# A change to a kernel

A Trainium2 kernel in Tile for eight cores. Each change is traced through the code before it is run; then its result is given, and at the end why.

## The inputs

From the reference program:

~~~python
kernel_name = 'mk_xattn_ffn_d1_seqx_r4_6f6e0c'
~~~

The reference program's inputs, by name, type and shape, before any split over the cores:

~~~text
x: bfloat16 [8, 512, 512]
ctx_512: bfloat16 [8, 1601, 128]
L0_xattn_Wq: bfloat16 [512, 512]
L0_xattn_Wkv_expand: bfloat16 [1024, 128]
L0_xattn_Wout: bfloat16 [512, 512]
L0_ffn_router_w: bfloat16 [4096, 512]
L0_ffn_router_b: bfloat16 [4096]
L0_ffn_expert_w: bfloat16 [8, 512, 512]
L0_ffn_expert_b: bfloat16 [8, 512]
~~~

## The kernel

This version passes the check below.

~~~python
import concourse.bass as bass
from concourse import mybir
from concourse.masks import make_identity
BF = mybir.dt.bfloat16
F32 = mybir.dt.float32
ACT = mybir.ActivationFunctionType
ALU = mybir.AluOpType
PSUM = bass.MemoryType.PSUM
P = 128
EPS = 1e-5
SCALE = 32.0 ** -0.5
GROUP = [list(range(8))]
WARM = 6
LB = 6
XB = (0.0, 0.0)
class Plan:
    def __init__(self):
        self.ops, self.last_w, self.readers = [], {}, {}
    def op(self, eng, dur, fn, r=(), w=(), bias=0.0, lat=0.17):
        i = len(self.ops)
        deps = set()
        for k in r:
            if k in self.last_w:
                deps.add(self.last_w[k])
            self.readers.setdefault(k, []).append(i)
        for k in w:
            if k in self.last_w:
                deps.add(self.last_w[k])
            deps.update(self.readers.pop(k, ()))
            self.last_w[k] = i
        deps.discard(i)
        tiles = []
        for k in list(r) + list(w):
            b = k[0] if isinstance(k, tuple) else k
            if isinstance(b, Slot) and b not in tiles:
                tiles.append(b)
                b.left += 1
        self.ops.append((eng, dur, fn, deps, tiles, bias, lat))
    def schedule(self):
        ops = self.ops
        n = len(ops)
        succ = [[] for _ in range(n)]
        need = [0] * n
        for i, o in enumerate(ops):
            need[i] = len(o[3])
            for d in o[3]:
                succ[d].append(i)
        rank = [0.0] * n
        for i in range(n - 1, -1, -1):
            t = max((rank[j] for j in succ[i]), default=0.0)
            rank[i] = t + ops[i][1] + ops[i][6]
        prio = [rank[i] + ops[i][5] for i in range(n)]
        ready = [0.0] * n
        free = {}
        avail = {}
        for i in range(n):
            if need[i] == 0:
                avail.setdefault(ops[i][0], []).append(i)
        order, start = [], [0.0] * n
        seq = {}
        left = {}
        endt = {}
        count = 0
        while count < n:
            best = None
            for e, lst in avail.items():
                f = free.get(e, 0.0)
                cand = []
                for i in lst:
                    t = max(f, ready[i])
                    ok = True
                    for b in ops[i][4]:
                        if b not in seq_no(self):
                            q = seq.setdefault(b.tag, [])
                            if len(q) >= b.bufs:
                                old = q[len(q) - b.bufs]
                                if left.get(old, old.left) > 0:
                                    ok = False
                                    break
                                t = max(t, endt[old] + 0.17)
                    if ok:
                        cand.append((t, i))
                if not cand:
                    continue
                t0 = min(c[0] for c in cand)
                pick = max((c for c in cand if c[0] <= t0 + 0.02), key=lambda c: (prio[c[1]], -c[1]))
                if best is None or pick[0] < best[0]:
                    best = (pick[0], pick[1], e)
            if best is None:
                for e, lst in avail.items():
                    for i in lst:
                        print(e, [(b.args[3], b.tag, b in seq_no(self), [(x.args[3], left.get(x, x.left)) for x in seq[b.tag]][-3:]) for b in ops[i][4]])
            t, i, e = best
            eng, dur, fn, deps, tiles, bias, lat = ops[i]
            start[i] = t
            free[e] = t + dur
            for b in tiles:
                if b not in seq_no(self):
                    seq_no(self).add(b)
                    seq[b.tag].append(b)
                left[b] = left.get(b, b.left) - 1
                endt[b] = max(endt.get(b, 0.0), t + dur + lat)
            avail[e].remove(i)
            for j in succ[i]:
                need[j] -= 1
                same = ops[j][0] == e
                ready[j] = max(ready[j], t + dur + ((0.06 if same and e != "PE" else 0.0) if same else lat))
                if need[j] == 0:
                    avail.setdefault(ops[j][0], []).append(j)
            order.append(i)
            count += 1
        order.sort(key=lambda i: (start[i], i))
        self.start = start
        self.order = order
        return max(start[i] + ops[i][1] for i in range(n))
def seq_no(plan):
    if not hasattr(plan, "_placed"):
        plan._placed = set()
    return plan._placed
class Slot:
    def __init__(self, pool, shape, dtype, name, tag, bufs=1):
        self.args = (pool, shape, dtype, name, tag, bufs)
        self.tag, self.bufs, self.left, self.tile = tag, bufs, 0, None
    def __getitem__(self, k):
        return self.get()[k]
    def get(self):
        if self.tile is None:
            pool, shape, dtype, name, tag, bufs = self.args
            self.tile = pool.tile(shape, dtype, name=name, tag=tag, bufs=bufs)
        return self.tile
def input_shard_spec():
    eight = ("core_a", "core_b", "hbm")
    return {"x": (eight, None, None), "ctx_512": (eight, None, None)}
def kernel(tc, ins, outs):
    nc = tc.nc
    out = outs[0]
    x, ctx = ins["x"], ins["ctx_512"]
    wq, wkv, wout = ins["L0_xattn_Wq"], ins["L0_xattn_Wkv_expand"], ins["L0_xattn_Wout"]
    rw, rb = ins["L0_ffn_router_w"], ins["L0_ffn_router_b"]
    ew, eb = ins["L0_ffn_expert_w"], ins["L0_ffn_expert_b"]
    ewf = ew.rearrange("e o h -> (e o) h")
    E = mybir.EngineType
    pl = Plan()
    op = pl.op
    with (
        tc.tile_pool(name="const", bufs=1) as cp,
        tc.tile_pool(name="work", bufs=1) as wp,
        tc.tile_pool(name="psum", bufs=1, space=PSUM) as pp,
        tc.manual_schedule(engines={E.PE, E.Activation, E.DVE, E.Pool, E.SP}),
    ):
        V, G, A, T = nc.vector, nc.gpsimd, nc.scalar, nc.tensor
        SY = nc.sync
        def load(dur, fn, w):
            op("DMA", dur, fn, w=w, lat=2.0)
        x_sb = cp.tile([P, 4, 512], BF, name="x_sb")
        wqT = Slot(cp, [P, 4, 512], BF, "wqT", "k0")
        ctxT = cp.tile([P, 1, 512], BF, name="ctxT")
        wkvT = cp.tile([P, 1, 1024], BF, name="wkvT")
        woutT = cp.tile([P, 4, 512], BF, name="woutT")
        rb_bf = cp.tile([P, 4, 8], BF, name="rb_bf")
        rw_all = cp.tile([P, 4, 4, 1024], BF, name="rw_all", tag="big32")
        eb_sb = cp.tile([P, 512], BF, name="eb_sb")
        ewT = [cp.tile([P, 4, 1024], BF, name=f"ewT{c}") for c in range(4)]
        op("DMA", 2.5, lambda: None, w=["dma0"], lat=0.0)
        for t in range(2):
            load(0.4, lambda t=t: A.dma_start(out=x_sb[:, t], in_=x[0, t * P:(t + 1) * P, :]), [("x", t)])
        load(0.45, lambda: SY.dma_start_transpose(out=ctxT[:], in_=ctx[0, 0:512, :]), ["ctxT"])
        load(1.8, lambda: SY.dma_start_transpose(out=wqT[:], in_=wq[:, :]), [(wqT, 0)])
        load(0.9, lambda: SY.dma_start_transpose(out=wkvT[:], in_=wkv[:, :]), ["wkvT"])
        load(0.8, lambda: A.dma_start(out=x_sb[:, 2:4], in_=x[0, 2 * P:4 * P, :].rearrange("(t p) h -> p t h", p=P)),
             [("x", 2), ("x", 3)])
        load(0.25, lambda: A.dma_start(out=rb_bf[:], in_=rb.rearrange("(c p e) -> p c e", c=4, p=P)), ["rb_bf"])
        load(1.8, lambda: SY.dma_start_transpose(out=woutT[:], in_=wout[:, :]), ["woutT"])
        for c in range(4):
            load(3.86, lambda c=c: SY.dma_start_transpose(out=rw_all[:, c], in_=rw[c * 1024:(c + 1) * 1024, :]), [("rw", c)])
        op("Pool", 0.45, lambda: G.memset(eb_sb[:], 0.0), w=["eb"], bias=500)
        def ld_eb():
            for g in range(2):
                SY.dma_start(out=eb_sb[:].rearrange("(j r) o -> j r o", r=32)[:, g, :], in_=eb[4 * g:4 * g + 4, :])
        op("DMA", 0.1, ld_eb, r=[("rw", 3)], w=["eb"], lat=2.0)
        for c in range(4):
            load(3.86, lambda c=c: SY.dma_start_transpose(out=ewT[c][:], in_=ewf[c * 1024:(c + 1) * 1024, :]), [("ew", c)])
        ident = cp.tile([P, P], BF, name="ident")
        op("Pool", 0.6, lambda: make_identity(nc, ident[:]), w=["ident"], bias=400)
        mhalf = cp.tile([P, 2], F32, name="mhalf")
        op("Pool", 0.03, lambda: G.memset(mhalf[:], -0.5), w=["mhalf"], bias=300)
        v = cp.tile([P, 4, 16, 33], BF, name="v")
        op("Pool", 0.28, lambda: G.memset(v[:, :, :, 32:33], 1.0), w=["vones"])
        onecol = [cp.tile([P, 32], BF, name=f"onecol{g}") for g in range(2)]
        for g in range(2):
            op("Pool", 0.06, lambda g=g: (G.memset(onecol[g][:], 0.0), G.memset(onecol[g][:, g:g + 1], 0.5)), w=["onecol"])
        rbias = cp.tile([P, 4, 8], F32, name="rbias")
        op("Pool", 0.15, lambda: G.tensor_copy(out=rbias[:], in_=rb_bf[:]), r=["rb_bf"], w=["rbias"])
        sel = cp.tile([P, 8, P], BF, name="sel")
        def mk_sel():
            G.memset(sel[:], 0.0)
            for e in range(8):
                r = 32 * (e % 4) + e // 4
                G.affine_select(out=sel[:, e], in_=sel[:, e], pattern=[[0, P]], compare_op=ALU.not_equal,
                                fill=1.0, base=-r, channel_multiplier=1)
        op("Pool", 2.8, mk_sel, w=["sel"], bias=-1000)
        warm = cp.tile([P, 512], BF, name="warm")
        op("DVE", 0.27, lambda: V.memset(warm[:], 0.0), w=["warm"], bias=1000)
        def sc_tile(name):
            return Slot(pp, [P, 2, 512], F32, name, "sc", 2)
        def rt_tile(shape, dt, name):
            return Slot(pp, shape, dt, name, "rt", 2)
        def ms_tile(shape, dt, name):
            return Slot(pp, shape, dt, name, "ms", 1)
        wps = sc_tile("wps")
        for _ in range(WARM):
            op("PE", 0.43, lambda: T.matmul(wps[:, 0], lhsT=warm[:, 0:P], rhs=warm[:], start=True, stop=True),
               r=["warm"], w=[(wps, 0)], bias=1000)
        def ln_stats(src, key):
            mv = wp.tile([P, 2], F32, name="bnmv", tag=f"mv{key}")
            rs = wp.tile([P, 1], F32, name="bnrs", tag=f"rs{key}")
            st = wp.tile([P, 6], F32, name="bnst", tag=f"st{key}")
            def f():
                V.bn_stats(out=st[:], in_=src)
                V.bn_aggr(out=mv[:], in_=st[:])
                V.tensor_scalar(out=rs[:], in0=mv[:, 1:2], scalar1=EPS, scalar2=None, op0=ALU.add)
            op("DVE", 1.0, f, r=[key], w=[("mv", key), ("rs", key)])
            op("Pool", 0.51, lambda: G.tensor_tensor(out=rs[:], in0=rs[:], in1=mhalf[:, 0:1], op=ALU.pow), r=["mhalf"], w=[("rs", key)])
            return mv, rs
        def ln_apply(dst, src, mv, rs):
            V.tensor_scalar(out=dst, in0=src, scalar1=mv[:, 0:1], scalar2=rs[:, 0:1], op0=ALU.subtract, op1=ALU.mult)
        xnT = Slot(cp, [P, 4, 512], BF, "xnT", "k4")
        qT = Slot(cp, [P, 4, 512], BF, "qT", "k1")
        kT = Slot(cp, [P, 4, 512], BF, "kT", "k2")
        an = Slot(cp, [P, 4, 512], BF, "an", "k3")
        x1 = cp.tile([P, 4, 512], F32, name="x1")
        hT = cp.tile([P, 4, 512], BF, name="hT")
        def norm(half):
            cold = 1.65 if half == 0 else 1.0
            for t in (2 * half, 2 * half + 1):
                xn = Slot(wp, [P, 512], BF, "xn", "xn", 4)
                mv, rs = ln_stats(x_sb[:, t], ("x", t))
                op("DVE", 0.32, lambda t=t, xn=xn, mv=mv, rs=rs: ln_apply(xn[:], x_sb[:, t], mv, rs),
                   r=[("x", t), ("mv", ("x", t)), ("rs", ("x", t))], w=[(xn, 0)])
                ps = rt_tile([P, 4, P], BF, "mmT")
                def tr(ps=ps, xn=xn):
                    for c in range(4):
                        T.transpose(ps[:, c], xn[:, c * P:(c + 1) * P], ident[:])
                op("PE", 0.26 * cold, tr, r=[(xn, 0), "ident"], w=[(ps, 0)], lat=0.2)
                op("ACT" if (half == 0 and t == 0) else "DVE", 0.34,
                   lambda t=t, ps=ps, a=(half == 0 and t == 0): (A.copy if a else V.tensor_copy)(out=xnT[:, :, t * P:(t + 1) * P], in_=ps[:]),
                   r=[(ps, 0)], w=[(xnT, t)])
            qs = slice(half * 256, half * 256 + 256)
            for c2 in range(2):
                ps = rt_tile([P, 2, 256], F32, "mmq")
                def mm(ps=ps, c2=c2):
                    for i in range(2):
                        c = 2 * c2 + i
                        for h in range(4):
                            T.matmul(ps[:, i], lhsT=wqT[:, h, c * P:(c + 1) * P], rhs=xnT[:, h, qs], start=h == 0, stop=h == 3)
                op("PE", 1.05 * cold, mm, r=[(wqT, 0), (xnT, 2 * half), (xnT, 2 * half + 1)], w=[(ps, 0)], lat=0.2)
                a = half == 0 and c2 == 0
                op("ACT" if a else "DVE", 0.5 if a else 0.6,
                   lambda ps=ps, c2=c2, a=a: (A.copy if a else V.tensor_copy)(out=qT[:, 2 * c2:2 * c2 + 2, qs], in_=ps[:]),
                   r=[(ps, 0)], w=[(qT, half, 2 * c2), (qT, half, 2 * c2 + 1)])
        def k_proj(c2):
            ps = sc_tile("mmk")
            def mm():
                for i in range(2):
                    c = 2 * c2 + i
                    T.matmul(ps[:, i], lhsT=wkvT[:, 0, c * P:(c + 1) * P], rhs=ctxT[:, 0, :], start=True, stop=True)
            op("PE", 0.8, mm, r=["wkvT", "ctxT"], w=[(ps, 0)], lat=0.2)
            op("ACT", 0.9, lambda: A.copy(out=kT[:, 2 * c2:2 * c2 + 2], in_=ps[:]), r=[(ps, 0)], w=[(kT, 2 * c2), (kT, 2 * c2 + 1)])
        def v_proj(k2):
            ps = sc_tile("mmv")
            def mm():
                for i in range(2):
                    k = 2 * k2 + i
                    T.matmul(ps[:, i], lhsT=ctxT[:, 0, k * P:(k + 1) * P], rhs=wkvT[:, 0, 512:1024], start=True, stop=True)
            op("PE", 0.7, mm, r=["wkvT", "ctxT"], w=[(ps, 0)], lat=0.2)
            op("DVE", 1.13, lambda: V.tensor_copy(out=v[:, 2 * k2:2 * k2 + 2, :, 0:32], in_=ps[:].rearrange("p i (h d) -> p i h d", h=16)),
               r=[(ps, 0), "vones"], w=[("v", k2)])
        def attention(half):
            q0 = half * 256
            rounds = [[(0, q0, 256), (1, q0, 256)]] if half else []
            rounds.append([(2 * half, q0, 256), (2 * half + 1, q0 + P, P)])
            for c in range(4):
                pts = {}
                used = []
                for rd in rounds:
                    n = sum(r[2] for r in rd)
                    for pr in range(2):
                        ps = sc_tile("sc")
                        def mm(ps=ps, rd=rd, pr=pr, c=c):
                            off = 0
                            for (kt, qs, qn) in rd:
                                for j in range(2):
                                    b = 32 * (2 * pr + j)
                                    T.matmul(ps[:, j, off:off + qn], lhsT=kT[b:b + 32, c, kt * P:(kt + 1) * P],
                                             rhs=qT[b:b + 32, c, qs:qs + qn], start=True, stop=True)
                                off += qn
                        op("PE", 0.33, mm, r=[(kT, c), (qT, half, c)], w=[(ps, 0)], lat=0.2, bias=-4 * c)
                        pt = Slot(wp, [P, 2, 512], BF, "pt", "pt", 6)
                        op("ACT", 0.07 + 2 * n * 0.00083, lambda ps=ps, pt=pt, n=n: A.activation(
                            out=pt[:, :, 0:n], in_=ps[:, :, 0:n], func=ACT.Exp, scale=SCALE), r=[(ps, 0)], w=[(pt, 0)], bias=-4 * c)
                        if rd is rounds[-1]:
                            def msk(pt=pt):
                                dg = pt[:, :, 0:512].rearrange("p j (b q) -> p j b q", q=256)[:, :, :, 0:P]
                                G.affine_select(out=dg, in_=dg, pattern=[[0, 2], [0, 2], [1, P]], compare_op=ALU.is_ge,
                                                fill=0.0, base=0, channel_multiplier=-1)
                            op("Pool", 0.58, msk, w=[(pt, 0)], bias=-4 * c)
                        used.append((pt, 0))
                        off = 0
                        for (kt, qs, qn) in rd:
                            for s in range(qn // P):
                                qt = (qs - q0) // P + s
                                for j in range(2):
                                    pts.setdefault((qt, 2 * pr + j), []).append((kt, pt, j, off + s * P))
                            off += qn
                po = Slot(pp, [P, 2, 4, 33], F32, "po", "po", 1)
                def pv(po=po, pts=pts, c=c):
                    for qt in range(2):
                        for j in range(4):
                            lst = pts[(qt, j)]
                            for i, (kt, pt, jj, o) in enumerate(lst):
                                T.matmul(po[:, qt, j, :], lhsT=pt[:, jj, o:o + P], rhs=v[:, kt, 4 * c + j, :],
                                         start=i == 0, stop=i == len(lst) - 1)
                op("PE", 0.8 if half else 0.34, pv, r=used + [("v", k) for k in range(half + 1)], w=[(po, 0)], lat=0.2)
                def fin(po=po, c=c):
                    rc = wp.tile([P, 2, 4, 1], F32, name="rc", tag="rc", bufs=2)
                    V.reciprocal(out=rc[:], in_=po[:, :, :, 32:33])
                    V.tensor_tensor(
                        out=an[:, 2 * half:2 * half + 2, c * P:(c + 1) * P].rearrange("p t (j d) -> p t j d", d=32),
                        in0=po[:, :, :, 0:32], in1=rc[:].to_broadcast([P, 2, 4, 32]), op=ALU.mult)
                op("DVE", 0.6, fin, r=[(po, 0)], w=[(an, half, c)])
        def tail(half):
            for t in (2 * half, 2 * half + 1):
                ps = ms_tile([P, 4, P], BF, "mmT")
                def tr(ps=ps, t=t):
                    for c in range(4):
                        T.transpose(ps[:, c], an[:, t, c * P:(c + 1) * P], ident[:])
                op("PE", 0.3, tr, r=[(an, half, c) for c in range(4)], w=[(ps, 0)], lat=0.2)
                aT = Slot(wp, [P, 4, P], BF, "aT", "aT", 2)
                op("ACT", 0.48, lambda ps=ps, aT=aT: A.copy(out=aT[:], in_=ps[:]), r=[(ps, 0)], w=[(aT, 0)])
                ps2 = rt_tile([P, 512], F32, "mmo")
                def mm(ps2=ps2, aT=aT):
                    for c in range(4):
                        T.matmul(ps2[:], lhsT=aT[:, c], rhs=woutT[:, c], start=c == 0, stop=c == 3)
                op("PE", 1.05, mm, r=[(aT, 0), "woutT"], w=[(ps2, 0)], lat=0.2)
                op("DVE", 0.6, lambda ps2=ps2, t=t: V.tensor_tensor(out=x1[:, t], in0=ps2[:], in1=x_sb[:, t], op=ALU.add),
                   r=[(ps2, 0), ("x", t)], w=[("x1", t)])
                mv, rs = ln_stats(x1[:, t], ("x1", t))
                hn = Slot(wp, [P, 512], BF, "hn", "hn", 2)
                op("DVE", 0.46, lambda t=t, hn=hn, mv=mv, rs=rs: ln_apply(hn[:], x1[:, t], mv, rs),
                   r=[("x1", t), ("mv", ("x1", t)), ("rs", ("x1", t))], w=[(hn, 0)])
                ps3 = ms_tile([P, 4, P], BF, "mmT")
                def tr3(ps3=ps3, hn=hn):
                    for c in range(4):
                        T.transpose(ps3[:, c], hn[:, c * P:(c + 1) * P], ident[:])
                op("PE", 0.26, tr3, r=[(hn, 0)], w=[(ps3, 0)], lat=0.2)
                op("DVE", 0.34, lambda t=t, ps3=ps3: V.tensor_copy(out=hT[:, :, t * P:(t + 1) * P], in_=ps3[:]),
                   r=[(ps3, 0)], w=[("hT", t)])
        def router(half, pc):
            qs = slice(half * 256, half * 256 + 256)
            for oc in range(4):
                L = Slot(wp, [P, 8, 256], BF, "L", "L", LB)
                mk = Slot(wp, [P, 8, 256], BF, "mk", "mk", LB)
                for ep in range(4):
                    ps = rt_tile([P, 2, 256], F32, "mmr")
                    def mm(ps=ps, oc=oc, ep=ep):
                        wv = rw_all[:, oc].rearrange("p h (o e) -> p h o e", e=8)
                        for i in range(2):
                            for h in range(4):
                                T.matmul(ps[:, i], lhsT=wv[:, h, :, 2 * ep + i], rhs=hT[:, h, qs], start=h == 0, stop=h == 3)
                    op("PE", 1.06, mm, r=[("rw", oc), ("hT", 2 * half), ("hT", 2 * half + 1)], w=[(ps, 0)], lat=0.2)
                    def ev(ps=ps, oc=oc, ep=ep, L=L):
                        for i in range(2):
                            e = 2 * ep + i
                            A.activation(out=L[:, e], in_=ps[:, i], func=ACT.Identity, bias=rbias[:, oc, e:e + 1])
                    op("ACT", 0.72, ev, r=[(ps, 0), "rbias"], w=[(L, ep // 2)])
                st = {}
                def top0(L=L, st=st):
                    a4 = wp.tile([P, 4, 256], BF, name="a4", tag="a4")
                    b4 = wp.tile([P, 4, 256], BF, name="b4", tag="b4")
                    V.tensor_tensor(out=a4[:], in0=L[:, 0:4], in1=L[:, 4:8], op=ALU.max)
                    V.tensor_tensor(out=b4[:], in0=L[:, 0:4], in1=L[:, 4:8], op=ALU.min)
                    m, lo = a4, b4
                    for w in (2, 1):
                        hi2 = wp.tile([P, w, 256], BF, name=f"hi{w}", tag=f"hi{w}")
                        t2 = wp.tile([P, w, 256], BF, name=f"t{w}", tag=f"t{w}")
                        u2 = wp.tile([P, w, 256], BF, name=f"u{w}", tag=f"u{w}")
                        lo2 = wp.tile([P, w, 256], BF, name=f"lo{w}", tag=f"lo{w}")
                        V.tensor_tensor(out=hi2[:], in0=m[:, 0:w], in1=m[:, w:2 * w], op=ALU.max)
                        V.tensor_tensor(out=t2[:], in0=m[:, 0:w], in1=m[:, w:2 * w], op=ALU.min)
                        V.tensor_tensor(out=u2[:], in0=lo[:, 0:w], in1=lo[:, w:2 * w], op=ALU.max)
                        V.tensor_tensor(out=lo2[:], in0=t2[:], in1=u2[:], op=ALU.max)
                        m, lo = hi2, lo2
                    s = wp.tile([P, 1, 256], BF, name="s", tag="s", bufs=2)
                    V.tensor_tensor(out=s[:], in0=m[:], in1=lo[:], op=ALU.add)
                    V.tensor_scalar(out=s[:], in0=s[:], scalar1=0.5, scalar2=None, op0=ALU.mult)
                    st["s"], st["lo"] = s, lo
                op("DVE", 3.9, top0, r=[(L, 0), (L, 1)], w=["top", (st_key := ("st", half, oc))])
                for g in range(2):
                    es = slice(4 * g, 4 * g + 4)
                    op("DVE", 0.62, lambda es=es, L=L, mk=mk, st=st: V.tensor_tensor(
                        out=mk[:, es], in0=L[:, es], in1=st["lo"][:].to_broadcast([P, 4, 256]), op=ALU.is_ge),
                       r=[(L, g), st_key], w=[(mk, g), ("topd", g)])
                    pl.readers.setdefault("top", []).append(len(pl.ops) - 1)
                    op("Pool", 2.07, lambda es=es, L=L, st=st: G.tensor_tensor(
                        out=L[:, es], in0=L[:, es], in1=st["s"][:].to_broadcast([P, 4, 256]), op=ALU.subtract),
                       r=[st_key], w=[(L, g)])
                    op("ACT", 0.92, lambda es=es, L=L: A.activation(out=L[:, es], in_=L[:, es], func=ACT.Tanh), w=[(L, g)])
                    op("DVE", 0.62, lambda es=es, L=L, mk=mk: V.tensor_tensor(
                        out=L[:, es], in0=L[:, es], in1=mk[:, es], op=ALU.mult), r=[(mk, g)], w=[(L, g)])
                    def cs(oc=oc, g=g, L=L, mk=mk):
                        for i, src in enumerate((mk, L)):
                            for j in range(4):
                                T.matmul(pc[32 * j:32 * j + 32, :], lhsT=onecol[g][:], rhs=src[:, 4 * g + j, :],
                                         start=oc == 0 and i == 0 and g == 0, stop=oc == 3 and i == 1 and g == 1)
                    op("PE", 0.4, cs, r=[(mk, g), (L, g), "onecol"] + [(an, 1, c) for c in range(4)], w=[(pc, 0)], lat=0.2)
        def expert(half, pc):
            qs = slice(half * 256, half * 256 + 256)
            csb = Slot(wp, [P, 256], BF, "csb", "csb", 2)
            op("DVE", 0.33, lambda: V.tensor_copy(out=csb[:], in_=pc[:]), r=[(pc, 0)], w=[(csb, 0)])
            y = sc_tile("y")
            for t in range(2):
                op("PE", 0.26, lambda t=t: T.matmul(y[:, t], lhsT=csb[:, t * P:(t + 1) * P], rhs=eb_sb[:], start=True, stop=False),
                   r=[(csb, 0), "eb"], w=[(y, t)], lat=0.2)
            chs = []
            for ep in range(4):
                ch = Slot(cp, [P, 2, 4, 256], BF, "ch", f"k{ep}")
                chs.append(ch)
                ps = ms_tile([P, 2, 256], F32, "cbp")
                def bc(ps=ps, ep=ep):
                    for i in range(2):
                        T.matmul(ps[:, i], lhsT=sel[:, 2 * ep + i], rhs=csb[:], start=True, stop=True)
                op("PE", 0.27, bc, r=[(csb, 0), "sel"], w=[(ps, 0)], lat=0.2)
                cb = Slot(wp, [P, 2, 256], BF, "cb", "cb", 2)
                op("ACT", 0.48, lambda ps=ps, cb=cb: A.copy(out=cb[:], in_=ps[:]), r=[(ps, 0)], w=[(cb, 0)])
                for i in range(2):
                    op("DVE", 0.6, lambda i=i, ch=ch, cb=cb: V.tensor_tensor(
                        out=ch[:, i], in0=hT[:, :, qs], in1=cb[:, i:i + 1].to_broadcast([P, 4, 256]), op=ALU.mult),
                       r=[(cb, 0), ("hT", 2 * half), ("hT", 2 * half + 1)], w=[(ch, i)])
            for t in range(2):
                for ep in range(4):
                    for i in range(2):
                        def mm(ch=chs[ep], ep=ep, i=i, t=t):
                            for h in range(4):
                                T.matmul(y[:, t], lhsT=ch[:, i, h, t * P:(t + 1) * P], rhs=ewT[ep][:, h, i * 512:i * 512 + 512],
                                         start=False, stop=ep == 3 and i == 1 and h == 3)
                        op("PE", 1.05, mm, r=[(chs[ep], i), ("ew", ep)], w=[(y, t)], lat=0.2, bias=XB[half])
                g = 2 * half + t
                op("DVE", 0.6, lambda t=t, g=g: V.tensor_tensor(out=yo[:, g], in0=y[:, t], in1=x1[:, g], op=ALU.add),
                   r=[(y, t), ("x1", g)], w=[(yo, g)])
                op("OUT", 3.0, lambda: None, r=[(yo, g)], w=[("ev", g)], lat=2.0)
                op("OUT", 3.1, lambda: None, r=[("ev", g)], w=[("out", g)], lat=2.0)
        yo = Slot(cp, [P, 4, 512], BF, "yo", "k4")
        norm(0)
        k_proj(0)
        v_proj(0)
        k_proj(1)
        attention(0)
        norm(1)
        v_proj(1)
        tail(0)
        attention(1)
        tail(1)
        pcs = [Slot(pp, [P, 256], F32, "pc", "po", 1) for _ in range(2)]
        router(0, pcs[0])
        router(1, pcs[1])
        expert(0, pcs[0])
        expert(1, pcs[1])
        print('MODEL', pl.schedule())
        for i in pl.order:
            pl.ops[i][2]()
        yo = yo.get()
        every = cp.tile([P, 4, 8, 512], BF, name="every", tag="big32")
        with tc.collective(replica_groups=GROUP, shared_outs=[every[:]], sems=4) as cc:
            for t in range(4):
                inc = cc.remote_dma_broadcast_einops(every[:, t], yo[:, t], remote_sem=cc.sems[t],
                                                     repeat="R p f -> S p R f")
                cc.wait_inc(cc.sems[t], inc, acquire=[every[:, t]])
        for t in range(4):
            SY.dma_start(out=out[:, t * P:(t + 1) * P, :].rearrange("r p o -> p r o"), in_=every[:, t])
~~~

## The check

Each version is built for the chip and then run in the instruction-level simulator with its race detector on. The run must end, and the outputs must be finite and agree with the reference within bounds. A version can fail by a data race, a semaphore race, a deadlock, NaN or inf, wrong values, a read of memory that it has not written, or a refusal by the build. The simulator fills memory that was never written with NaN and refuses most reads of bytes that still belong to an earlier tile. Tile gives a tile its slot at its first write; tiles of one tag take their slots in the order in which the code first writes them, while other ready work may be reordered; a deadlock over slots is found when the kernel is built.

## Change 1, to the kernel above

~~~diff
--- before.py
+++ after.py
@@ -12,12 +12,39 @@
 GROUP = [list(range(8))]
 WARM = 6
 LB = 6
-XB = (0.0, 0.0)
+BIAS = {
+    'a0ACT': 110.6, 'a0DVE': 292.0, 'a0PE': 213.2, 'a0Pool': 23.8, 'a1ACT': 134.1, 'a1DVE': -178.3, 'a1PE':
+    -296.3, 'a1Pool': -361.1, 'kvACT': -54.2, 'kvDVE': 420.6, 'kvPE': 353.4, 'n0DVE': -20.7, 'n0PE': 31.9,
+    'n0Pool': 86.1, 'n1DVE': -229.5, 'n1PE': -592.7, 'n1Pool': 17.2, 'r0ACT': -420.3, 'r0DVE': -408.1, 'r0PE':
+    -470.8, 'r0Pool': -870.1, 'r1ACT': -215.3, 'r1DVE': 72.0, 'r1PE': -261.6, 'r1Pool': -68.1, 't0ACT': 309.7,
+    't0DVE': 73.6, 't0PE': 664.5, 't0Pool': 898.6, 't1ACT': 699.4, 't1DVE': 241.1, 't1PE': 212.2, 't1Pool':
+    624.6, 'v1DVE': 516.7, 'v1PE': 258.2, 'x0ACT': -588.7, 'x0DVE': 142.7, 'x0PE': 146.3, 'x1ACT': 288.8,
+    'x1DVE': 115.8, 'x1PE': -190.3, 'y0DVE': -399.9, 'y0OUT': -279.8, 'y0PE': -284.9, 'y1DVE': -835.6,
+    'y1OUT': -601.3, 'y1PE': -644.3
+}
+PICK = {
+    'kv8': 'ACT', 'kv9': 'DVE', 'n01': 'Pool', 'n04': 'ACT', 'n110': 'Pool', 'n111': 'ACT', 'n115': 'ACT',
+    'r025': 'DVE', 'r026': 'DVE', 'r030': 'Pool', 'r032': 'Pool', 'r038': 'Pool', 'r040': 'Pool', 'r042':
+    'DVE', 'r045': 'DVE', 'r046': 'Pool', 'r048': 'Pool', 'r053': 'DVE', 'r054': 'Pool', 'r055': 'DVE',
+    'r163': 'DVE', 'r164': 'Pool', 'r171': 'DVE', 'r184': 'DVE', 'r187': 'DVE', 'r188': 'Pool', 't017': 'DVE',
+    't018': 'ACT', 't122': 'ACT', 't124': 'ACT', 'x089': 'ACT', 'x091': 'Pool', 'x094': 'Pool', 'x095':
+    'Pool', 'x1103': 'DVE', 'x1104': 'Pool', 'x1106': 'DVE', 'x1108': 'Pool', 'x1110': 'Pool', 'x1112': 'DVE',
+    'x1114': 'Pool'
+}
 class Plan:
     def __init__(self):
         self.ops, self.last_w, self.readers = [], {}, {}
+        self.label = ""
+        self.lab = []
+        self.flex, self.nflex = {}, 0
     def op(self, eng, dur, fn, r=(), w=(), bias=0.0, lat=0.17):
         i = len(self.ops)
+        if isinstance(eng, dict):
+            self.nflex += 1
+            tag = f"{self.label}{self.nflex}"
+            self.flex[tag] = (i, eng, fn)
+            pick = PICK.get(tag, next(iter(eng)))
+            dur, fn, eng = eng[pick], (lambda g=fn, e=pick: g(e)), pick
         deps = set()
         for k in r:
             if k in self.last_w:
@@ -35,7 +62,8 @@
             if isinstance(b, Slot) and b not in tiles:
                 tiles.append(b)
                 b.left += 1
-        self.ops.append((eng, dur, fn, deps, tiles, bias, lat))
+        self.ops.append((eng, dur, fn, deps, tiles, bias + BIAS.get(self.label + eng, 0.0), lat))
+        self.lab.append(self.label)
     def schedule(self):
         ops = self.ops
         n = len(ops)
@@ -86,10 +114,6 @@
                 pick = max((c for c in cand if c[0] <= t0 + 0.02), key=lambda c: (prio[c[1]], -c[1]))
                 if best is None or pick[0] < best[0]:
                     best = (pick[0], pick[1], e)
-            if best is None:
-                for e, lst in avail.items():
-                    for i in lst:
-                        print(e, [(b.args[3], b.tag, b in seq_no(self), [(x.args[3], left.get(x, x.left)) for x in seq[b.tag]][-3:]) for b in ops[i][4]])
             t, i, e = best
             eng, dur, fn, deps, tiles, bias, lat = ops[i]
             start[i] = t
@@ -112,7 +136,7 @@
         order.sort(key=lambda i: (start[i], i))
         self.start = start
         self.order = order
-        return max(start[i] + ops[i][1] for i in range(n))
+        return max(start[i] + ops[i][1] + ops[i][6] for i in range(n))
 def seq_no(plan):
     if not hasattr(plan, "_placed"):
         plan._placed = set()
@@ -150,6 +174,10 @@
     ):
         V, G, A, T = nc.vector, nc.gpsimd, nc.scalar, nc.tensor
         SY = nc.sync
+        def copy(e, out, in_):
+            (A.copy if e == "ACT" else V.tensor_copy)(out=out, in_=in_)
+        def tt(e, **kw):
+            (G if e == "Pool" else V).tensor_tensor(**kw)
         def load(dur, fn, w):
             op("DMA", dur, fn, w=w, lat=2.0)
         x_sb = cp.tile([P, 4, 512], BF, name="x_sb")
@@ -222,8 +250,8 @@
             op("DVE", 1.0, f, r=[key], w=[("mv", key), ("rs", key)])
             op("Pool", 0.51, lambda: G.tensor_tensor(out=rs[:], in0=rs[:], in1=mhalf[:, 0:1], op=ALU.pow), r=["mhalf"], w=[("rs", key)])
             return mv, rs
-        def ln_apply(dst, src, mv, rs):
-            V.tensor_scalar(out=dst, in0=src, scalar1=mv[:, 0:1], scalar2=rs[:, 0:1], op0=ALU.subtract, op1=ALU.mult)
+        def ln_apply(dst, src, mv, rs, e="DVE"):
+            (G if e == "Pool" else V).tensor_scalar(out=dst, in0=src, scalar1=mv[:, 0:1], scalar2=rs[:, 0:1], op0=ALU.subtract, op1=ALU.mult)
         xnT = Slot(cp, [P, 4, 512], BF, "xnT", "k4")
         qT = Slot(cp, [P, 4, 512], BF, "qT", "k1")
         kT = Slot(cp, [P, 4, 512], BF, "kT", "k2")
@@ -235,15 +263,14 @@
             for t in (2 * half, 2 * half + 1):
                 xn = Slot(wp, [P, 512], BF, "xn", "xn", 4)
                 mv, rs = ln_stats(x_sb[:, t], ("x", t))
-                op("DVE", 0.32, lambda t=t, xn=xn, mv=mv, rs=rs: ln_apply(xn[:], x_sb[:, t], mv, rs),
+                op({"DVE": 0.32, "Pool": 0.55}, 0, lambda e, t=t, xn=xn, mv=mv, rs=rs: ln_apply(xn[:], x_sb[:, t], mv, rs, e),
                    r=[("x", t), ("mv", ("x", t)), ("rs", ("x", t))], w=[(xn, 0)])
                 ps = rt_tile([P, 4, P], BF, "mmT")
                 def tr(ps=ps, xn=xn):
                     for c in range(4):
                         T.transpose(ps[:, c], xn[:, c * P:(c + 1) * P], ident[:])
                 op("PE", 0.26 * cold, tr, r=[(xn, 0), "ident"], w=[(ps, 0)], lat=0.2)
-                op("ACT" if (half == 0 and t == 0) else "DVE", 0.34,
-                   lambda t=t, ps=ps, a=(half == 0 and t == 0): (A.copy if a else V.tensor_copy)(out=xnT[:, :, t * P:(t + 1) * P], in_=ps[:]),
+                op({"DVE": 0.34, "ACT": 0.48}, 0, lambda e, t=t, ps=ps: copy(e, xnT[:, :, t * P:(t + 1) * P], ps[:]),
                    r=[(ps, 0)], w=[(xnT, t)])
             qs = slice(half * 256, half * 256 + 256)
             for c2 in range(2):
@@ -254,9 +281,7 @@
                         for h in range(4):
                             T.matmul(ps[:, i], lhsT=wqT[:, h, c * P:(c + 1) * P], rhs=xnT[:, h, qs], start=h == 0, stop=h == 3)
                 op("PE", 1.05 * cold, mm, r=[(wqT, 0), (xnT, 2 * half), (xnT, 2 * half + 1)], w=[(ps, 0)], lat=0.2)
-                a = half == 0 and c2 == 0
-                op("ACT" if a else "DVE", 0.5 if a else 0.6,
-                   lambda ps=ps, c2=c2, a=a: (A.copy if a else V.tensor_copy)(out=qT[:, 2 * c2:2 * c2 + 2, qs], in_=ps[:]),
+                op({"DVE": 0.6, "ACT": 0.48}, 0, lambda e, ps=ps, c2=c2: copy(e, qT[:, 2 * c2:2 * c2 + 2, qs], ps[:]),
                    r=[(ps, 0)], w=[(qT, half, 2 * c2), (qT, half, 2 * c2 + 1)])
         def k_proj(c2):
             ps = sc_tile("mmk")
@@ -265,7 +290,7 @@
                     c = 2 * c2 + i
                     T.matmul(ps[:, i], lhsT=wkvT[:, 0, c * P:(c + 1) * P], rhs=ctxT[:, 0, :], start=True, stop=True)
             op("PE", 0.8, mm, r=["wkvT", "ctxT"], w=[(ps, 0)], lat=0.2)
-            op("ACT", 0.9, lambda: A.copy(out=kT[:, 2 * c2:2 * c2 + 2], in_=ps[:]), r=[(ps, 0)], w=[(kT, 2 * c2), (kT, 2 * c2 + 1)])
+            op({"ACT": 0.9, "DVE": 1.13}, 0, lambda e: copy(e, kT[:, 2 * c2:2 * c2 + 2], ps[:]), r=[(ps, 0)], w=[(kT, 2 * c2), (kT, 2 * c2 + 1)])
         def v_proj(k2):
             ps = sc_tile("mmv")
             def mm():
@@ -273,7 +298,7 @@
                     k = 2 * k2 + i
                     T.matmul(ps[:, i], lhsT=ctxT[:, 0, k * P:(k + 1) * P], rhs=wkvT[:, 0, 512:1024], start=True, stop=True)
             op("PE", 0.7, mm, r=["wkvT", "ctxT"], w=[(ps, 0)], lat=0.2)
-            op("DVE", 1.13, lambda: V.tensor_copy(out=v[:, 2 * k2:2 * k2 + 2, :, 0:32], in_=ps[:].rearrange("p i (h d) -> p i h d", h=16)),
+            op({"DVE": 1.13, "ACT": 0.93}, 0, lambda e: copy(e, v[:, 2 * k2:2 * k2 + 2, :, 0:32], ps[:].rearrange("p i (h d) -> p i h d", h=16)),
                r=[(ps, 0), "vones"], w=[("v", k2)])
         def attention(half):
             q0 = half * 256
@@ -336,7 +361,7 @@
                         T.transpose(ps[:, c], an[:, t, c * P:(c + 1) * P], ident[:])
                 op("PE", 0.3, tr, r=[(an, half, c) for c in range(4)], w=[(ps, 0)], lat=0.2)
                 aT = Slot(wp, [P, 4, P], BF, "aT", "aT", 2)
-                op("ACT", 0.48, lambda ps=ps, aT=aT: A.copy(out=aT[:], in_=ps[:]), r=[(ps, 0)], w=[(aT, 0)])
+                op({"ACT": 0.48, "DVE": 0.34}, 0, lambda e, ps=ps, aT=aT: copy(e, aT[:], ps[:]), r=[(ps, 0)], w=[(aT, 0)])
                 ps2 = rt_tile([P, 512], F32, "mmo")
                 def mm(ps2=ps2, aT=aT):
                     for c in range(4):
@@ -353,7 +378,7 @@
                     for c in range(4):
                         T.transpose(ps3[:, c], hn[:, c * P:(c + 1) * P], ident[:])
                 op("PE", 0.26, tr3, r=[(hn, 0)], w=[(ps3, 0)], lat=0.2)
-                op("DVE", 0.34, lambda t=t, ps3=ps3: V.tensor_copy(out=hT[:, :, t * P:(t + 1) * P], in_=ps3[:]),
+                op({"DVE": 0.34, "ACT": 0.48}, 0, lambda e, t=t, ps3=ps3: copy(e, hT[:, :, t * P:(t + 1) * P], ps3[:]),
                    r=[(ps3, 0)], w=[("hT", t)])
         def router(half, pc):
             qs = slice(half * 256, half * 256 + 256)
@@ -368,13 +393,17 @@
                             for h in range(4):
                                 T.matmul(ps[:, i], lhsT=wv[:, h, :, 2 * ep + i], rhs=hT[:, h, qs], start=h == 0, stop=h == 3)
                     op("PE", 1.06, mm, r=[("rw", oc), ("hT", 2 * half), ("hT", 2 * half + 1)], w=[(ps, 0)], lat=0.2)
-                    def ev(ps=ps, oc=oc, ep=ep, L=L):
+                    def ev(en, ps=ps, oc=oc, ep=ep, L=L):
                         for i in range(2):
                             e = 2 * ep + i
-                            A.activation(out=L[:, e], in_=ps[:, i], func=ACT.Identity, bias=rbias[:, oc, e:e + 1])
-                    op("ACT", 0.72, ev, r=[(ps, 0), "rbias"], w=[(L, ep // 2)])
-                st = {}
-                def top0(L=L, st=st):
+                            if en == "ACT":
+                                A.activation(out=L[:, e], in_=ps[:, i], func=ACT.Identity, bias=rbias[:, oc, e:e + 1])
+                            else:
+                                V.tensor_scalar(out=L[:, e], in0=ps[:, i], scalar1=rbias[:, oc, e:e + 1], scalar2=None, op0=ALU.add)
+                    op({"ACT": 0.72, "DVE": 0.68}, 0, ev, r=[(ps, 0), "rbias"], w=[(L, ep // 2)])
+                sS = Slot(wp, [P, 1, 256], BF, "s", "s", 3)
+                lS = Slot(wp, [P, 1, 256], BF, "lo1", "lo1", 3)
+                def top0(L=L, sS=sS, lS=lS):
                     a4 = wp.tile([P, 4, 256], BF, name="a4", tag="a4")
                     b4 = wp.tile([P, 4, 256], BF, name="b4", tag="b4")
                     V.tensor_tensor(out=a4[:], in0=L[:, 0:4], in1=L[:, 4:8], op=ALU.max)
@@ -384,39 +413,37 @@
                         hi2 = wp.tile([P, w, 256], BF, name=f"hi{w}", tag=f"hi{w}")
                         t2 = wp.tile([P, w, 256], BF, name=f"t{w}", tag=f"t{w}")
                         u2 = wp.tile([P, w, 256], BF, name=f"u{w}", tag=f"u{w}")
-                        lo2 = wp.tile([P, w, 256], BF, name=f"lo{w}", tag=f"lo{w}")
+                        lo2 = wp.tile([P, w, 256], BF, name=f"lo{w}", tag=f"lo{w}") if w == 2 else lS.get()
                         V.tensor_tensor(out=hi2[:], in0=m[:, 0:w], in1=m[:, w:2 * w], op=ALU.max)
                         V.tensor_tensor(out=t2[:], in0=m[:, 0:w], in1=m[:, w:2 * w], op=ALU.min)
                         V.tensor_tensor(out=u2[:], in0=lo[:, 0:w], in1=lo[:, w:2 * w], op=ALU.max)
                         V.tensor_tensor(out=lo2[:], in0=t2[:], in1=u2[:], op=ALU.max)
                         m, lo = hi2, lo2
-                    s = wp.tile([P, 1, 256], BF, name="s", tag="s", bufs=2)
+                    s = sS.get()
                     V.tensor_tensor(out=s[:], in0=m[:], in1=lo[:], op=ALU.add)
                     V.tensor_scalar(out=s[:], in0=s[:], scalar1=0.5, scalar2=None, op0=ALU.mult)
-                    st["s"], st["lo"] = s, lo
-                op("DVE", 3.9, top0, r=[(L, 0), (L, 1)], w=["top", (st_key := ("st", half, oc))])
+                op("DVE", 3.9, top0, r=[(L, 0), (L, 1)], w=[(sS, 0), (lS, 0)])
                 for g in range(2):
                     es = slice(4 * g, 4 * g + 4)
-                    op("DVE", 0.62, lambda es=es, L=L, mk=mk, st=st: V.tensor_tensor(
-                        out=mk[:, es], in0=L[:, es], in1=st["lo"][:].to_broadcast([P, 4, 256]), op=ALU.is_ge),
-                       r=[(L, g), st_key], w=[(mk, g), ("topd", g)])
-                    pl.readers.setdefault("top", []).append(len(pl.ops) - 1)
-                    op("Pool", 2.07, lambda es=es, L=L, st=st: G.tensor_tensor(
-                        out=L[:, es], in0=L[:, es], in1=st["s"][:].to_broadcast([P, 4, 256]), op=ALU.subtract),
-                       r=[st_key], w=[(L, g)])
+                    op("DVE", 0.62, lambda es=es, L=L, mk=mk, lS=lS: V.tensor_tensor(
+                        out=mk[:, es], in0=L[:, es], in1=lS[:].to_broadcast([P, 4, 256]), op=ALU.is_ge),
+                       r=[(L, g), (lS, 0)], w=[(mk, g)])
+                    op({"Pool": 2.07, "DVE": 0.62}, 0, lambda e, es=es, L=L, sS=sS: tt(e,
+                        out=L[:, es], in0=L[:, es], in1=sS[:].to_broadcast([P, 4, 256]), op=ALU.subtract),
+                       r=[(sS, 0)], w=[(L, g)])
                     op("ACT", 0.92, lambda es=es, L=L: A.activation(out=L[:, es], in_=L[:, es], func=ACT.Tanh), w=[(L, g)])
-                    op("DVE", 0.62, lambda es=es, L=L, mk=mk: V.tensor_tensor(
+                    op({"DVE": 0.62, "Pool": 2.07}, 0, lambda e, es=es, L=L, mk=mk: tt(e,
                         out=L[:, es], in0=L[:, es], in1=mk[:, es], op=ALU.mult), r=[(mk, g)], w=[(L, g)])
                     def cs(oc=oc, g=g, L=L, mk=mk):
                         for i, src in enumerate((mk, L)):
                             for j in range(4):
                                 T.matmul(pc[32 * j:32 * j + 32, :], lhsT=onecol[g][:], rhs=src[:, 4 * g + j, :],
                                          start=oc == 0 and i == 0 and g == 0, stop=oc == 3 and i == 1 and g == 1)
-                    op("PE", 0.4, cs, r=[(mk, g), (L, g), "onecol"] + [(an, 1, c) for c in range(4)], w=[(pc, 0)], lat=0.2)
+                    op("PE", 0.3, cs, r=[(mk, g), (L, g), "onecol"] + [(an, 1, c) for c in range(4)], w=[(pc, 0)], lat=0.2)
         def expert(half, pc):
             qs = slice(half * 256, half * 256 + 256)
             csb = Slot(wp, [P, 256], BF, "csb", "csb", 2)
-            op("DVE", 0.33, lambda: V.tensor_copy(out=csb[:], in_=pc[:]), r=[(pc, 0)], w=[(csb, 0)])
+            op({"DVE": 0.33, "ACT": 0.27}, 0, lambda e: copy(e, csb[:], pc[:]), r=[(pc, 0)], w=[(csb, 0)])
             y = sc_tile("y")
             for t in range(2):
                 op("PE", 0.26, lambda t=t: T.matmul(y[:, t], lhsT=csb[:, t * P:(t + 1) * P], rhs=eb_sb[:], start=True, stop=False),
@@ -431,11 +458,12 @@
                         T.matmul(ps[:, i], lhsT=sel[:, 2 * ep + i], rhs=csb[:], start=True, stop=True)
                 op("PE", 0.27, bc, r=[(csb, 0), "sel"], w=[(ps, 0)], lat=0.2)
                 cb = Slot(wp, [P, 2, 256], BF, "cb", "cb", 2)
-                op("ACT", 0.48, lambda ps=ps, cb=cb: A.copy(out=cb[:], in_=ps[:]), r=[(ps, 0)], w=[(cb, 0)])
+                op({"ACT": 0.48, "DVE": 0.6}, 0, lambda e, ps=ps, cb=cb: copy(e, cb[:], ps[:]), r=[(ps, 0)], w=[(cb, 0)])
                 for i in range(2):
-                    op("DVE", 0.6, lambda i=i, ch=ch, cb=cb: V.tensor_tensor(
+                    op({"DVE": 0.6, "Pool": 2.07}, 0, lambda e, i=i, ch=ch, cb=cb: tt(e,
                         out=ch[:, i], in0=hT[:, :, qs], in1=cb[:, i:i + 1].to_broadcast([P, 4, 256]), op=ALU.mult),
                        r=[(cb, 0), ("hT", 2 * half), ("hT", 2 * half + 1)], w=[(ch, i)])
+            pl.label = f"y{half}"
             for t in range(2):
                 for ep in range(4):
                     for i in range(2):
@@ -443,29 +471,41 @@
                             for h in range(4):
                                 T.matmul(y[:, t], lhsT=ch[:, i, h, t * P:(t + 1) * P], rhs=ewT[ep][:, h, i * 512:i * 512 + 512],
                                          start=False, stop=ep == 3 and i == 1 and h == 3)
-                        op("PE", 1.05, mm, r=[(chs[ep], i), ("ew", ep)], w=[(y, t)], lat=0.2, bias=XB[half])
+                        op("PE", 1.05, mm, r=[(chs[ep], i), ("ew", ep)], w=[(y, t)], lat=0.2)
                 g = 2 * half + t
                 op("DVE", 0.6, lambda t=t, g=g: V.tensor_tensor(out=yo[:, g], in0=y[:, t], in1=x1[:, g], op=ALU.add),
                    r=[(y, t), ("x1", g)], w=[(yo, g)])
                 op("OUT", 3.0, lambda: None, r=[(yo, g)], w=[("ev", g)], lat=2.0)
                 op("OUT", 3.1, lambda: None, r=[("ev", g)], w=[("out", g)], lat=2.0)
         yo = Slot(cp, [P, 4, 512], BF, "yo", "k4")
+        pl.label = "n0"
         norm(0)
+        pl.label = "kv"
         k_proj(0)
         v_proj(0)
         k_proj(1)
+        pl.label = "a0"
         attention(0)
+        pl.label = "n1"
         norm(1)
+        pl.label = "v1"
         v_proj(1)
+        pl.label = "t0"
         tail(0)
+        pl.label = "a1"
         attention(1)
+        pl.label = "t1"
         tail(1)
         pcs = [Slot(pp, [P, 256], F32, "pc", "po", 1) for _ in range(2)]
+        pl.label = "r0"
         router(0, pcs[0])
+        pl.label = "r1"
         router(1, pcs[1])
+        pl.label = "x0"
         expert(0, pcs[0])
+        pl.label = "x1"
         expert(1, pcs[1])
-        print('MODEL', pl.schedule())
+        pl.schedule()
         for i in pl.order:
             pl.ops[i][2]()
         yo = yo.get()
~~~

### Trace

1. The hunks in order.
 - `XB` goes; `BIAS` and `PICK` tables come in.
 - `Plan.op` accepts a dict of engines, builds a tag from the label plus a global counter, and adds a label bias to priority.
 - The debug print for `best is None` goes. The `schedule` return value gains latency.
 - `copy`, `tt` and an engine argument for `ln_apply` are added.
 - The `xn`, `xnT`, `qT`, `kT`, `v`, `aT`, `hT`, `csb`, `cb` and `ch` ops, the router evacuation, the subtract and the mask product become choosable.
 - `s` and `lo1` become Slots of 3 buffers; the keys "top", "topd" and `st_key` go.
 - The model time of `cs` becomes 0.3. Labels are set between calls, and `print('MODEL', ...)` goes.

2. Question: does each `PICK` tag land on an op that offers that engine? `nflex` is global and rises at each dict op.
 - norm(0): 1 ln, 2 xnT, 3 ln, 4 xnT, 5 and 6 qT. `n01` Pool is an ln, `n04` ACT a copy.
 - kv: 7 kT, 8 v, 9 kT. `kv8` ACT and `kv9` DVE are both offered.
 - norm(1): 10 to 15. `n110` is an ln, `n111` an xnT copy, `n115` a qT copy.
 - v1 is 16. tail(0) is 17 to 20: `t017` DVE for aT, `t018` ACT for hT. tail(1) is 21 to 24: `t122` and `t124` are hT copies.
 - Any missing key falls back to `next(iter(eng))`.

3. The router has 8 dict ops per oc: 4 evacuations, then subtract and product for g=0, then for g=1. r0 is 25 to 56.
 - oc=0: 25 and 26 are evacuations on DVE; 30 and 32 are products on Pool.
 - oc=1: 38 and 40 are products.
 - oc=2: 42 is an evacuation, 45 a subtract on DVE, 46 and 48 products.
 - oc=3: 53 and 55 are subtracts on DVE, 54 a product.
 - r1 is 57 to 88: 63 and 71 are subtracts, 64 a product, 84 an evacuation, 87 a subtract, 88 a product.
 - x0 is 89 to 101: 89 csb; 91, 94 and 95 are ch products. The label turns to `y0` only after 101.
 - x1 is 102 to 114: cb at 103, 106, 109, 112; 104, 108, 110 and 114 are ch products.
 Every key names an offered engine, so no `eng[pick]` KeyError arises.

4. Question: does any Pool choice touch PSUM? The Trainium skill's PSUM page bars GpSimd from it. Pool is offered for `ln_apply(xn[:], x_sb[:, t], mv, rs, e)`, the L subtract, the product `in0=L[:, es], in1=mk[:, es]`, and `in0=hT[:, :, qs], in1=cb[...]`. All are SBUF tiles. The PSUM sources `ps` and `pc` are offered only ACT and DVE. The new DVE evacuation has one PSUM tensor input and a fp32 `[P,1]` scalar `rbias`, within the rule of one PSUM tensor input. The ACT copy into `v` has matching shapes [P,2,16,32] on both sides. These operands close.

5. Closures: `lambda g=fn, e=pick: g(e)` binds the original `fn`, because the right side is evaluated before the tuple assignment. `ev(en, ...)` keeps `e` as its expert index, separate from `en`. The remaining lambdas take `e` first and bind loop values by default. In `k_proj`, `v_proj` and `expert`, `ps`, `csb` and `pc` belong to one call each. `copy` and `tt` are defined before any op runs.

6. `lo1` and `s`: formerly the "top" key kept the next `top0` behind the `is_ge` readers, since `lo1` had one buffer. Question: can a later `top0` overwrite a `lo1` still needed?
 - `top0` declares `w=[(sS, 0), (lS, 0)]`; two `is_ge` ops read `(lS, 0)` and two subtracts read `(sS, 0)`. Each Slot therefore has `left` = 3.
 - oc=0, 1, 2 of r0 fill three buffers. The fourth tile is held by `left.get(old, old.left) > 0` until the first has no user left, then starts no earlier than `endt[old] + 0.17`.
 - At the eighth `top0` the tile three places earlier is tested in the same way.
 - In the w=1 pass, `lS.get()` is written from `t2` and `u2`, then read into `s`. The reader `lS[:]` uses the same tile object.
 The other scratch tiles (`a4`, `b4`, `hi*`, `t*`, `u*`, `lo2`) are written and last read within one `top0`, all on DVE and emitted together. Tile derives the waits from those accesses. This closes.

7. L and mk dependencies: the subtract writes `(L, g)`, so it collects `top0` and `is_ge` among its readers. Tanh and the product are chained by `w=[(L, g)]`; the product reads `(mk, g)`; `cs` reads both. Changing engine can change latency but leaves every edge. The dropped `("topd", g)` had no reader.

8. Does emission order stay a legal order under the new biases? Bias enters only `prio`, which breaks ties among candidates within 0.02 of the earliest. An op becomes available at `need[j] == 0` and starts no earlier than its predecessor's start plus duration. A new Slot tile starts after the old one's last end. Sorting on `(start[i], i)` is therefore a linear order in which every producer and every old-slot user precedes its successor. The engines run in that one order, so cross-engine waits cannot form a ring.

9. Could the greedy planner itself get stuck, so that `t, i, e = best` unpacks None?
 - `po`: `cs` reads all `(an, 1, c)`, so `pc` follows attention. If pc[1] came before pc[0], four r0 L tiles would be held against `LB = 6` and r1 would lack two, a jam. r1 needs tail(1), which itself needs every `(an, 1, c)`, plus matmuls, a 3.9 `top0`, and more. r0 needs hT of half 0 and the rw loads, with slack during attention(1), so its first `cs` should be ready first despite its bias of -470.8 against -261.6.
 - `cb` with 2 buffers: x1 could take both while x0 lacks one, but csb of x1 needs pc[1], which follows csb of x0 and the remaining r1 sums. The cb copies of x0 need only short work before that.
 - `k3`: ch of ep=3 waits for `an`, whose users include all `cs` of r1; r1 needs nothing from x0 but its csb copy, which reads pc[0] and waits for no ch.
 The planner is deterministic; no full hand run of it is made, so a small doubt remains.

10. Accumulation: `cs` ops of one pc are chained through `(pc, 0)`, so oc=0, g=0, i=0 with `start` comes first in each quadrant. `y` is chained per t, beginning with the bias matmul. Neither is altered.

11. Space. const: 24576 (x_sb and k0 to k4) + 7168 (ctxT, wkvT, woutT) + 32768 (rw) + 1024 (eb) + 32768 (ewT) + 20192 (rest) = 118496 bytes. work: pt 12288, L and mk 49152, xn 4096, hn, aT and cb 6144, csb 1024, a4 and b4 4096, the w=2 tiles 4096, hi1, t1 and u1 1536, s and lo1 3072, small tiles about 832, giving 86336. The total is 204832 against about 212,800 usable. Growth is only 1536. PSUM remains 4+2+1+1 banks.

12. Values: each swapped op computes the same formula with the same output dtype, so only rounding could differ. Collective and output lines are unchanged.

13. Weighing: the riskiest new access is the rotated `lo1`/`s` tile read by `is_ge` and the subtract, closed by the `left` test and `w=[(sS, 0), (lS, 0)]`. The residual risk is a jammed planner under the new biases, which step 9 finds unlikely. The forecast is a pass.

Verdict before the run: it passes the check (chance of passing: 88 in 100).

### Result

The version passed the check.

## Why change 1 passed

A near version deadlocked:

~~~text
concourse.bass_interp.DeadlockException: Deadlock detected!
Tile s_1435 (needed by I-1436, InstTensorTensor from kernel.py::422) is waiting for a slot of tag 's' (without tag= or offset=, a tile's tag is its name) of pool 'work' (bufs=2); all of that tag's slots are held by s_1219, s_1321.
Tile cb_1490 (needed by I-1491, InstTensorCopy from kernel.py::178) is waiting for a slot of tag 'cb' (without tag= or offset=, a tile's tag is its name) of pool 'work' (bufs=2); all of that tag's slots are held by cb_1458, cb_1476.
If the tiles on a line above must be live at the same time, raise bufs= for their tag or give some of them another tag.
[cut]
~~~

From that version to this one:

~~~diff
--- before.py
+++ after.py
@@ -14,21 +14,21 @@
 LB = 6
 BIAS = {
-    'a0ACT': 4.3, 'a0DVE': -15.9, 'a0PE': -156.7, 'a0Pool': -255.6, 'a1ACT': 165.2, 'a1DVE': -320.8, 'a1PE':
-    -399.2, 'a1Pool': -69.1, 'kvACT': -60.4, 'kvDVE': 514.7, 'kvPE': 454.5, 'n0DVE': 260.9, 'n0PE': 208.3,
-    'n0Pool': 85.1, 'n1DVE': -110.7, 'n1PE': -144.5, 'n1Pool': 301.6, 'r0ACT': -354.8, 'r0DVE': -731.7,
-    'r0PE': -554.8, 'r0Pool': -944.9, 'r1ACT': 108.9, 'r1DVE': 3.2, 'r1PE': 150.8, 'r1Pool': 149.0, 't0ACT':
-    433.4, 't0DVE': 353.2, 't0PE': 336.8, 't0Pool': 556.3, 't1ACT': 754.8, 't1DVE': 264.6, 't1PE': 114.3,
-    't1Pool': 504.6, 'v1DVE': 101.1, 'v1PE': -207.0, 'x0ACT': -530.5, 'x0DVE': 168.4, 'x0PE': 17.4, 'x1ACT':
-    143.0, 'x1DVE': 54.6, 'x1PE': -248.2, 'y0DVE': -223.7, 'y0OUT': 174.0, 'y0PE': -84.6, 'y1DVE': -284.5,
-    'y1OUT': -72.3, 'y1PE': -584.8
+    'a0ACT': 110.6, 'a0DVE': 292.0, 'a0PE': 213.2, 'a0Pool': 23.8, 'a1ACT': 134.1, 'a1DVE': -178.3, 'a1PE':
+    -296.3, 'a1Pool': -361.1, 'kvACT': -54.2, 'kvDVE': 420.6, 'kvPE': 353.4, 'n0DVE': -20.7, 'n0PE': 31.9,
+    'n0Pool': 86.1, 'n1DVE': -229.5, 'n1PE': -592.7, 'n1Pool': 17.2, 'r0ACT': -420.3, 'r0DVE': -408.1, 'r0PE':
+    -470.8, 'r0Pool': -870.1, 'r1ACT': -215.3, 'r1DVE': 72.0, 'r1PE': -261.6, 'r1Pool': -68.1, 't0ACT': 309.7,
+    't0DVE': 73.6, 't0PE': 664.5, 't0Pool': 898.6, 't1ACT': 699.4, 't1DVE': 241.1, 't1PE': 212.2, 't1Pool':
+    624.6, 'v1DVE': 516.7, 'v1PE': 258.2, 'x0ACT': -588.7, 'x0DVE': 142.7, 'x0PE': 146.3, 'x1ACT': 288.8,
+    'x1DVE': 115.8, 'x1PE': -190.3, 'y0DVE': -399.9, 'y0OUT': -279.8, 'y0PE': -284.9, 'y1DVE': -835.6,
+    'y1OUT': -601.3, 'y1PE': -644.3
 }
 PICK = {
-    'kv7': 'DVE', 'n113': 'ACT', 'n114': 'ACT', 'n115': 'ACT', 'r025': 'DVE', 'r026': 'DVE', 'r028': 'DVE',
-    'r030': 'Pool', 'r038': 'Pool', 'r040': 'Pool', 'r046': 'Pool', 'r048': 'Pool', 'r053': 'DVE', 'r054':
-    'Pool', 'r056': 'Pool', 'r161': 'DVE', 'r162': 'Pool', 'r163': 'DVE', 'r164': 'Pool', 'r171': 'DVE',
-    'r172': 'Pool', 'r176': 'DVE', 'r184': 'DVE', 'r185': 'DVE', 'r187': 'DVE', 'r188': 'Pool', 't017': 'DVE',
-    't019': 'DVE', 't122': 'ACT', 't124': 'ACT', 'v116': 'ACT', 'x0101': 'Pool', 'x089': 'ACT', 'x092':
-    'Pool', 'x094': 'Pool', 'x098': 'Pool', 'x1102': 'ACT', 'x1105': 'Pool', 'x1107': 'Pool', 'x1109': 'DVE',
-    'x1111': 'Pool', 'x1112': 'DVE'
+    'kv8': 'ACT', 'kv9': 'DVE', 'n01': 'Pool', 'n04': 'ACT', 'n110': 'Pool', 'n111': 'ACT', 'n115': 'ACT',
+    'r025': 'DVE', 'r026': 'DVE', 'r030': 'Pool', 'r032': 'Pool', 'r038': 'Pool', 'r040': 'Pool', 'r042':
+    'DVE', 'r045': 'DVE', 'r046': 'Pool', 'r048': 'Pool', 'r053': 'DVE', 'r054': 'Pool', 'r055': 'DVE',
+    'r163': 'DVE', 'r164': 'Pool', 'r171': 'DVE', 'r184': 'DVE', 'r187': 'DVE', 'r188': 'Pool', 't017': 'DVE',
+    't018': 'ACT', 't122': 'ACT', 't124': 'ACT', 'x089': 'ACT', 'x091': 'Pool', 'x094': 'Pool', 'x095':
+    'Pool', 'x1103': 'DVE', 'x1104': 'Pool', 'x1106': 'DVE', 'x1108': 'Pool', 'x1110': 'Pool', 'x1112': 'DVE',
+    'x1114': 'Pool'
 }
 class Plan:
@@ -402,6 +402,7 @@
                                 V.tensor_scalar(out=L[:, e], in0=ps[:, i], scalar1=rbias[:, oc, e:e + 1], scalar2=None, op0=ALU.add)
                     op({"ACT": 0.72, "DVE": 0.68}, 0, ev, r=[(ps, 0), "rbias"], w=[(L, ep // 2)])
-                st = {}
-                def top0(L=L, st=st):
+                sS = Slot(wp, [P, 1, 256], BF, "s", "s", 3)
+                lS = Slot(wp, [P, 1, 256], BF, "lo1", "lo1", 3)
+                def top0(L=L, sS=sS, lS=lS):
                     a4 = wp.tile([P, 4, 256], BF, name="a4", tag="a4")
                     b4 = wp.tile([P, 4, 256], BF, name="b4", tag="b4")
@@ -413,5 +414,5 @@
                         t2 = wp.tile([P, w, 256], BF, name=f"t{w}", tag=f"t{w}")
                         u2 = wp.tile([P, w, 256], BF, name=f"u{w}", tag=f"u{w}")
-                        lo2 = wp.tile([P, w, 256], BF, name=f"lo{w}", tag=f"lo{w}")
+                        lo2 = wp.tile([P, w, 256], BF, name=f"lo{w}", tag=f"lo{w}") if w == 2 else lS.get()
                         V.tensor_tensor(out=hi2[:], in0=m[:, 0:w], in1=m[:, w:2 * w], op=ALU.max)
                         V.tensor_tensor(out=t2[:], in0=m[:, 0:w], in1=m[:, w:2 * w], op=ALU.min)
@@ -419,18 +420,16 @@
                         V.tensor_tensor(out=lo2[:], in0=t2[:], in1=u2[:], op=ALU.max)
                         m, lo = hi2, lo2
-                    s = wp.tile([P, 1, 256], BF, name="s", tag="s", bufs=2)
+                    s = sS.get()
                     V.tensor_tensor(out=s[:], in0=m[:], in1=lo[:], op=ALU.add)
                     V.tensor_scalar(out=s[:], in0=s[:], scalar1=0.5, scalar2=None, op0=ALU.mult)
-                    st["s"], st["lo"] = s, lo
-                op("DVE", 3.9, top0, r=[(L, 0), (L, 1)], w=["top", (st_key := ("st", half, oc))])
+                op("DVE", 3.9, top0, r=[(L, 0), (L, 1)], w=[(sS, 0), (lS, 0)])
                 for g in range(2):
                     es = slice(4 * g, 4 * g + 4)
-                    op("DVE", 0.62, lambda es=es, L=L, mk=mk, st=st: V.tensor_tensor(
-                        out=mk[:, es], in0=L[:, es], in1=st["lo"][:].to_broadcast([P, 4, 256]), op=ALU.is_ge),
-                       r=[(L, g), st_key], w=[(mk, g), ("topd", g)])
-                    pl.readers.setdefault("top", []).append(len(pl.ops) - 1)
-                    op({"Pool": 2.07, "DVE": 0.62}, 0, lambda e, es=es, L=L, st=st: tt(e,
-                        out=L[:, es], in0=L[:, es], in1=st["s"][:].to_broadcast([P, 4, 256]), op=ALU.subtract),
-                       r=[st_key], w=[(L, g)])
+                    op("DVE", 0.62, lambda es=es, L=L, mk=mk, lS=lS: V.tensor_tensor(
+                        out=mk[:, es], in0=L[:, es], in1=lS[:].to_broadcast([P, 4, 256]), op=ALU.is_ge),
+                       r=[(L, g), (lS, 0)], w=[(mk, g)])
+                    op({"Pool": 2.07, "DVE": 0.62}, 0, lambda e, es=es, L=L, sS=sS: tt(e,
+                        out=L[:, es], in0=L[:, es], in1=sS[:].to_broadcast([P, 4, 256]), op=ALU.subtract),
+                       r=[(sS, 0)], w=[(L, g)])
                     op("ACT", 0.92, lambda es=es, L=L: A.activation(out=L[:, es], in_=L[:, es], func=ACT.Tanh), w=[(L, g)])
                     op({"DVE": 0.62, "Pool": 2.07}, 0, lambda e, es=es, L=L, mk=mk: tt(e,
~~~

The place most likely to break was `s`, one value per `top0`, rotating through a few buffers while the emission order comes from the planner. In the near version `s` was a plain `wp.tile(... tag="s", bufs=2)`, unknown to `schedule`. The key "top" collected only the `is_ge` ops as extra readers, so a later `top0` waited for the readers of `lo1` but not for the subtracts that read `s`.

The planner could therefore emit a third `top0` before a subtract of an earlier one. The message shows the result: a further `s` tile, s_1435, needed by an InstTensorTensor, waits while s_1219 and s_1321 hold both slots. Likely the add into `s` sits on the vector queue ahead of work that a holder's last reader needs; the message does not name that reader. The `cb` wait is named beside it, and its part in the cycle is not shown.

Here `sS` and `lS` are Slots. `top0` declares `w=[(sS, 0), (lS, 0)]`, and the subtract `r=[(sS, 0)]`, so each counts three users. The test `left.get(old, old.left) > 0` holds back a fourth `top0` until the oldest tile's users have been placed. The emission order then respects the slots. The first kernel had the same untracked `s`; its fixed engines and biases gave an order that built.

The deciding rule comes from the code and the message; the `BIAS` and `PICK` tables and the buffers of `s` (two to three) and `lo1` (one to three) differ between the two versions as well.

On a chip. No chip run of this version is shown, and a pass in the simulator leaves that open.

The trace in hindsight. The forecast was right. Step 6 decided it: it counted three users per Slot and found the `left` test. Its account of the earlier code covers `lo1` and the "top" key only; it does not say that subtract readers of `s` were outside that key, which is the gap the near run met.

Step 11 counts right. The remaining const tiles are ident 256, mhalf 32 (8 bytes, padded to 32 per partition), v 4224, two onecol 128, rb_bf 64, rbias 128, sel 2048, warm 1024 and x1 and hT 12288, in all 20192, so const is 118496 and the total 204832.

Step 9 left open whether the planner jams; the pass settles that for these tables. Its reasoning there rested on estimated timing, without a full hand run.

To carry over. When a planner orders instructions and a rotating tile is shared across engines, check that every reader of that tile is declared to the planner's slot accounting, including readers that a neighbouring tile's key does not cover.
